# A change to a kernel

A Trainium2 kernel in raw Bass. Each change is traced through the code before it is run; then its result is given, and at the end why.

## The inputs

From the reference program:

~~~python
kernel_name = 'mk_vit_tower_postln_d2_tok_img768_r4_273c7a'
~~~

The reference program's inputs, by name, type and shape:

~~~text
x: float32 [32, 3, 64, 64]
L0_tok_W_proj: float32 [192, 768]
L0_tok_b_proj: float32 [192]
L0_tok_g_in: float32 [768]
L0_tok_g_out: float32 [192]
L0_attn_Wq: float32 [192, 192]
L0_attn_bq: float32 [192]
L0_attn_Wk: float32 [192, 192]
L0_attn_bk: float32 [192]
L0_attn_Wv: float32 [192, 192]
L0_attn_bv: float32 [192]
L0_attn_Aq: float32 [2, 192]
L0_attn_Bq: float32 [192, 2]
L0_attn_Ak: float32 [2, 192]
L0_attn_Bk: float32 [192, 2]
L0_attn_Av: float32 [2, 192]
L0_attn_Bv: float32 [192, 2]
L0_attn_Wo: float32 [192, 192]
L0_attn_bo: float32 [192]
L0_attn_Wg: float32 [8, 16]
L0_attn_bg: float32 [8]
L0_attn_gru_const: float32 [1, 12, 1, 1]
L0_attn_rel_embed: float32 [80, 12]
L0_ffn_ln_gamma: float32 [192]
L0_ffn_ln_beta: float32 [192]
L0_ffn_router_w: float32 [192, 8]
L0_ffn_w1: float32 [8, 192, 768]
L0_ffn_w2: float32 [8, 768, 192]
L1_attn_time_maa_x: float32 [1, 1, 192]
L1_attn_time_maa_w: float32 [1, 1, 192]
L1_attn_time_maa_k: float32 [1, 1, 192]
L1_attn_time_maa_v: float32 [1, 1, 192]
L1_attn_time_maa_r: float32 [1, 1, 192]
L1_attn_time_maa_g: float32 [1, 1, 192]
L1_attn_maa_w1: float32 [192, 160]
L1_attn_maa_w2: float32 [5, 32, 192]
L1_attn_time_decay: float32 [1, 1, 192]
L1_attn_decay_w1: float32 [192, 64]
L1_attn_decay_w2: float32 [64, 192]
L1_attn_lucid_temp: float32 [1, 12, 1, 1]
L1_attn_Wr: float32 [192, 192]
L1_attn_Wk: float32 [192, 192]
L1_attn_Wv: float32 [192, 192]
L1_attn_Wg: float32 [192, 192]
L1_attn_Wo: float32 [192, 192]
L1_attn_ln_w: float32 [192]
L1_attn_ln_b: float32 [192]
L1_ffn_gate_w: float32 [192, 8]
L1_ffn_gate_b: float32 [8]
L1_ffn_w1: float32 [8, 192, 768]
L1_ffn_b1: float32 [8, 768]
L1_ffn_w2: float32 [8, 768, 192]
L1_ffn_b2: float32 [8, 192]
~~~

## The kernel

This version passes the check below. Parts that the changes do not touch are left out, as marked.

~~~python
from contextlib import ExitStack
from itertools import chain, islice
import numpy as np
import concourse.bass as bass
from concourse import mybir
F32 = mybir.dt.float32
F32R = mybir.dt.float32r
I32 = mybir.dt.int32
U32 = mybir.dt.uint32
ALU = mybir.AluOpType
ACT = mybir.ActivationFunctionType
AX = mybir.AxisListType
BATCH, T, D, HEADS, HD = 32, 16, 192, 12, 16
# ... lines 14 to 20 stand in the diff
SYS = 96
W1COLS, W2COLS = 2 * DFF, FCH * D
RING = 2
# ... lines 24 to 28 left out
def _columns(*spec):
    at, out = 0, {}
    for name, width in spec:
        out[name] = (at, width)
        at += width
    return out, at
CONST, NCONST = _columns(
    ("ident", 128), ("shift", 128), ("cums", 256), ("headsum", 128), ("head8", 8), ("quad4", 4),
    ("head12", 24), ("off_pair", 32), ("even", 1), ("odd", 1), ("lower", 32), ("upper", 32),
    ("anti16", 128), ("iota8", 8), ("one", 1), ("neghalf", 1), ("eye16", 16))
ROW, NROW = _columns(
    ("b_proj", D), ("g_out", D), ("ln_gamma", D), ("ln_beta", D), ("ln_w", D), ("ln_b", D),
    ("gru", HEADS), ("lucid", HEADS), ("gate_b", NEXP), ("bg", 8))
TOKP, NTOKP = _columns(("w", PCH * D), ("gin", PCH))
ATT0, NATT0 = _columns(("wn", 2 * 3 * (D + 1)), ("wt", 2 * 3 * D), ("wo", 2 * D), ("wg", 16),
                       ("rel", T * HEADS))
ATT1, NATT1 = _columns(("maa_w1", 2 * 160), ("maa_w2", 2 * D), ("maa", 12), ("w4", 2 * 4 * D),
                       ("dw1", 2 * 64), ("dw2", D), ("wo", 2 * D), ("router", 16), ("gate", 16), ("b1", NEXP * FCH),
                       ("b2", D))
def vit_tower_kernel(nc, consts, rows, x_t, tok_pack, att0_pack, lora_pack, bias_pack, att1_pack, w1_l0, w2_l0, w1_l1, w2_l1,
                     p_dram, s_dram, out):
    ctx = ExitStack()
    with ctx:
        def sb(name, shape, dt=F32):
            return ctx.enter_context(nc.sbuf_tensor(name, shape, dt))
        def sem(name):
            return ctx.enter_context(nc.semaphore(name))
        bank = [ctx.enter_context(nc.psum_tensor(f"bank{i}", [128, 512], F32)) for i in range(8)]
        arena = sb("arena", [128, ARENA])
        used = [0, 0]
        def shared(layer, shape):
            n = int(np.prod(shape[1:]))
            at = used[layer]
            used[layer] += n
            assert used[layer] <= ARENA, (layer, used)
            names = " ".join(f"a{i}" for i in range(len(shape) - 1))
            ap = arena[0:shape[0], at:at + n]
# ... lines 66 to 72 stand in the diff
        lora = scratch[0:2, 2, NTOKP:NTOKP + 3 * 2 * D]
        con = sb("con", [128, NCONST])
        row = sb("row", [128, NROW])
# ... lines 76 to 80 left out
        w2 = sb("w2", [128, NEXP, W2COLS])
        def c(name, p=128):
            a, n = CONST[name]
            return con[0:p, a:a + n]
# ... lines 85 to 96 left out
        b64 = scratch[:, 2, NTOKP + 6 * D:NTOKP + 9 * D].rearrange("p (j n) -> p j n", j=3)
# ... lines 98 to 109 left out
        b2 = col(att1, ATT1, "b2", 8)
# ... lines 111 to 113 left out
        h3 = h0
        acc = sb("acc", [128, TILES, D])
        pre = sb("pre", [128, TILES, D])
        xffn = pre
# ... lines 118 to 121 left out
        f0 = [sb(f"f0_{n}", [128, HALVES, HT]) for n in ("att", "ffn")] * 2
        f1 = [sb(f"f1_{n}", [128, HALVES, HT]) for n in ("att", "ffn")] * 2
        def expanded(n):
            half = scratch[:, n // 2, (n % 2) * 1536:(n % 2 + 1) * 1536]
# ... lines 126 to 128 left out
        x_hi = sb("x_hi", [128, HALVES, HT], F32R)
        x_lo = sb("x_lo", [128, HALVES, HT], F32R)
        x_tail = sb("x_tail", [128, HALVES, HT], F32R)
# ... lines 132 to 134 left out
        wgsum = sb("wgsum", [128, 2, 2])
        wgx = shared(0, [128, 2, HEADS, 2])
        bgs = sb("bgs", [128, 2])
# ... lines 138 to 144 stand in the diff
        prob = shared(0, [128, 2, HEADS, 32])
        smax = sb("smax", [128, 2, HEADS])
        atr = sb("atr", [128, 2, 3, 128])
        vx, ptr = vx1, atr
        ct0 = sb("ct0", [128, HT])
        ct1 = sb("ct1", [128, HT])
        lg = sb("lg", [128, 2, NEXP])
# ... lines 152 to 155 left out
        hot = sb("hot", [128, 2, 2, NEXP])
        gts = sb("gts", [128, TILES, NEXP])
        gts_t = sb("gts_t", [8, 2, 128])
        hid = scratch[:, 2, :].rearrange("p (a j n) -> p a j n", a=2, j=FCH)
# ... lines 160 to 171 left out
        sysm_all = sb("sysm", [128, 2, T, T + HD])
        cs0 = scratch[:, 1, 0:2 * HT].rearrange("p (i d k) -> p i d k", i=2, d=2)
        cs1 = scratch[0:D1, 1, 2 * HT:4 * HT].rearrange("p (i d k) -> p i d k", i=2, d=2)
# ... lines 175 to 187 left out
        amix = sb("amix", [128, 2, HEADS, 32])
        gram = [[acc[:, 2 * s:2 * s + 2].rearrange("p a n -> p (a n)").rearrange("p (h k) -> p h k", h=HEADS),
                 pre[:, 2 * s:2 * s + 2].rearrange("p a n -> p (a n)").rearrange("p (h k) -> p h k", h=HEADS)]
                for s in range(HALVES)]
        pv = shared(1, [128, 2, HEADS, T + HD])
        pmat = pv[:, :, :, 0:T]
        temp = sb("temp", [128, 3, HEADS])
        sysm = sysm_all[0:SYS]
        prod = arena[0:SYS, PROD_AT:PROD_AT + 2 * T * (T + HD)].rearrange("p (i t k) -> p i t k", i=2, t=T)
        piv = sb("piv", [SYS, 2])
        gsum = sb("gsum", [128, 24])
        gsq = scratch[:, 1, 0:2 * D].rearrange("p (a n) -> p a n", a=2)
        names = """ld_const ld_row ld_tok ld_att0 ld_att1 st_out
            wtok_scaled xsq_ready tok_y tok_ss y_ready y_sq2 h0_ready wo_read wo1_read g_raw
# ... lines 202 to 204 left out
            x_ready ff_tr ff_ft x_hi_ready x_lo_ready w1_hi_ready w1_lo_ready ff_lg top_in top_exp gts_ready gt_tr gt_ev b2_mm acc_init
            h_mm h_act y_mm y_act acc_add
# ... lines 207 to 212 left out
        S = {n: sem(n) for n in names}
        ld_x = [sem(f"ld_x{ch}") for ch in range(PCH)]
        ld_w1 = [sem(f"ld_w1_{slot}") for slot in range(RING)]
        ld_w2 = [[sem(f"ld_w2_{l}_{e}") for e in range(NEXP)] for l in range(2)]
        uses = [(l, s, e) for l in range(2) for s in range(HALVES) for e in range(NEXP)]
# ... lines 218 to 223 stand in the diff
            for j in quadrants:
                for b in range(4):
                    copy(dst[32 * j:32 * j + 32, b::4, :, j, :], src[32 * b:32 * b + 32, :, :, j, :]).then_inc(done, 1)
        def after_banks(s):
            return (bx, by, bz) if s else (bank[0], bank[1], bank[2])
# ... lines 229 to 234 left out
        def run(*steps):
            for _ in chain(*steps):
                pass
        def weave(order, **steps):
            for name in order:
                next(steps[name], None)
            for rest in steps.values():
                for _ in rest:
                    pass
# ... lines 244 to 254 stand in the diff
            shape[axis] = n
            return a.broadcast_to(shape)
        @block.sync
        def _(sp):
# ... lines 259 to 263 left out
            for e in range(NEXP):
                sp.dma_start(w2[:, e, :], w2_l0[e]).then_inc(ld_w2[0][e], 16)
            for s in range(HALVES):
# ... lines 267 to 271 left out
                for i in range(2):
                    src = p_dram[2 * s + i].rearrange("h (b t) k -> (h b) t k", t=T)
                    sp.dma_start(sysm[:, i], src).then_inc(S["ld_g"], 16)
# ... lines 275 to 279 left out
                for i in range(2):
                    sp.dma_start(vals[:, i].rearrange("p (h k) -> p h k", h=HEADS),
# ... lines 282 to 289 left out
        def _(pe):
            mm = nc.tensor.matmul
            def tokens():
                pe.wait_ge(S["ld_const"], 16)
                pe.wait_ge(S["wtok_scaled"], 1)
                for ch in range(PCH):
                    pe.wait_ge(ld_x[ch], 16)
                    for t in range(TILES):
                        last = mm(bank[t][:, 0:D], xt[:, ch, t * 128:(t + 1) * 128], wtok[:, ch, :],
# ... lines 299 to 301 left out
                for t in range(TILES):
                    for ch in range(PCH):
                        last = mm(bank[4][:, t:t + 1], xsq[:, ch, t * 128:(t + 1) * 128], c("one"),
                                  start=ch == 0, stop=ch == PCH - 1)
                last.then_inc(S["tok_ss"], 1)
            def composites():
                pe.wait_ge(S["ld_att0"], 48)
                for j in range(3):
                    mm(bank[5 + j][:, 0:D], lora_w[:, j, 0, 0:128], lora_w[:, j, 1, :], start=True, stop=True)
                    last = mm(bank[5 + j][0:D1, D:2 * D], lora_w[:, j, 0, 128:D], lora_w[:, j, 1, :],
# ... lines 312 to 314 left out
                for j in range(3):
                    for e0, e1, o in ((0, 128, 0), (128, D + 1, D)):
                        mm(bank[5 + j][0:e1 - e0, o:o + D], wn[:, 0, j, e0:e1], wt[:, 0, j, :],
                           start=True, stop=False)
                        last = mm(bank[5 + j][0:e1 - e0, o:o + D], wn[0:D1, 1, j, e0:e1], wt[0:D1, 1, j, :],
# ... lines 320 to 322 left out
                mm(bank[0][:, 0:T * HEADS], c("anti16", T), rel[0:T, :], start=True, stop=True).then_inc(S["posb_mm"], 1)
            def transpose_half(src, s, dst):
                for i in range(2):
                    t = 2 * s + i
                    nc.tensor.transpose(dst[:, i * 128:(i + 1) * 128], src[:, t, 0:128], c("ident"))
                    tail = src[:, t, 128:D]
                    last = nc.tensor.transpose(dst[0:D1, HT + i * 128:HT + (i + 1) * 128], tail, c("ident"))
                return last
            def attention0(s):
# ... lines 332 to 338 stand in the diff
                pe.wait_ge(S["ones_set"], 2)
                fa, fb = f0[0][:, s, :], f1[0][0:D1 + 1, s, :]
# ... lines 341 to 355 left out
                for i, bk in enumerate((by, bz)):
# ... lines 357 to 368 left out
                for i, bk in enumerate((bx, by)):
                    pe.wait_ge(S["p_ready"], 2 * s + i + 1)
                    p = prob[:, i].rearrange("p h k -> p (h k)")
                    for g in range(3):
                        last = nc.tensor.transpose(bk[:, g * 128:(g + 1) * 128], p[:, g * 128:(g + 1) * 128], c("ident"))
# ... lines 374 to 390 left out
                    last = mm(o, ct1[0:D1 + 1, i * 128:(i + 1) * 128], wo0[0:D1 + 1, 1, :], start=False, stop=True)
                last.then_inc(S["a0_wo"], 1)
# ... lines 393 to 433 stand in the diff
                    mm(o, hi[:, j:j + 128], x_lo[:, s, :], start=False, stop=False)
                    j += DFF
                    mm(o, hi[:, j:j + 128], x_tail[:, s, :], start=False, stop=False)
                    last = mm(o, lo[0:D1, j:j + 128], x_tail[0:D1, s, :], start=False, stop=True)
                last.then_inc(S["h_mm"], 1)
            def down(l, s, e, i):
                n = (2 * l + s) * NEXP + e
                pe.wait_ge(ld_w2[l][e], 16)
                pe.wait_ge(S["h_act"], 3 * (n + 1))
# ... lines 443 to 445 left out
                for j in range(FCH):
                    last = mm(bank[4][:, i * D:(i + 1) * D], hid[:, n % 2, j, i * 128:(i + 1) * 128],
                              w[:, j, :], start=j == 0, stop=j == FCH - 1)
# ... lines 449 to 455 stand in the diff
                        for jp in range(3):
                            up(l, s, e, jp)
                            yield
                    if e:
                        for i in range(2):
                            down(l, s, e - 1, i)
                            yield
            def pre1(s):
# ... lines 464 to 479 left out
                for n, m in enumerate(MIX_ORDER):
# ... lines 481 to 530 left out
                for i, bk in enumerate((bz, bx)):
# ... lines 532 to 544 left out
                for i, banks in enumerate(((bx, by), (bz, bx))):
# ... lines 546 to 552 left out
                for i, bk in enumerate((by, bx)):
                    pe.wait_ge(S["a_mix"], 2 * s + i + 1)
                    a = amix[:, i].rearrange("p h k -> p (h k)")
                    for g in range(3):
                        last = nc.tensor.transpose(bk[:, g * 128:(g + 1) * 128], a[:, g * 128:(g + 1) * 128], c("ident"))
# ... lines 558 to 568 left out
            def post1(s):
                pa, pb, pc = after_banks(s)
                pe.wait_ge(S["at_ready"], 2 * (s + 1))
                pe.wait_ge(S["x_placed"], 16 * (s + 1))
                for i in range(2):
                    for b in range(4):
                        n = 4 * i + b
                        for g in range(3):
                            last = mm(pc[32 * b:32 * b + 32, i * D + g * 64:i * D + (g + 1) * 64],
                                      atr[:, i, g, 32 * b:32 * b + 32], vx1[:, n, g].rearrange("p h k -> p (h k)"),
                                      start=True, stop=True)
                last.then_inc(S["a1_y"], 1)
                yield
                pe.wait_ge(S["gn_ready"], s + 1)
                transpose_half(gsq, 0, pa).then_inc(S["a1_ytr"], 1)
                yield
                pe.wait_ge(S["yt_ready"], 2 * (s + 1))
                for i in range(2):
                    o = pc[:, i * D:(i + 1) * D]
                    mm(o, ct0[:, i * 128:(i + 1) * 128], wo1[:, 0, :], start=True, stop=False)
                    last = mm(o, ct1[0:D1, i * 128:(i + 1) * 128], wo1[0:D1, 1, :], start=False, stop=True)
                last.then_inc(S["a1_wo"], 1)
# ... lines 591 to 603 stand in the diff
            def link(ins):
                count[0] += 1
                ins.then_inc(S["act_chain"], 1)
                act.wait_ge(S["act_chain"], count[0])
# ... lines 608 to 622 left out
            def copy_ft(n, s, src, ready, got, inc, full=False):
                act.wait_ge(S[ready], got)
                f(f0[n][:, s, :], src[:, 0:HT], ACT.Copy).then_inc(S[inc], 1)
                f(f1[n][0:D1, s, :], src[0:D1, HT:2 * HT], ACT.Copy).then_inc(S[inc], 1)
                if full:
                    f(f1[n][D1:128, s, :], src[0:D1, HT:2 * HT], ACT.Copy).then_inc(S[inc], 1)
            def attention0(s):
                copy_ft(0, s, bx, "a0_tr", s + 1, "a0_ft")
                yield
                act.wait_ge(S["a0_q"], s + 1)
                f(q0, by[:, 0:HT], ACT.Copy).then_inc(S["q_ready"], 1)
                f(q1, by[0:D1, HT:], ACT.Copy).then_inc(S["q_ready"], 1)
                act.wait_ge(S["gate_in"], s + 1)
                f(vals[:].rearrange("p i k -> p (i k)"), bx[:, 0:2 * D], ACT.Copy).then_inc(S["v_out"], 1)
                g = gates0[:].rearrange("p i h a -> p (i h a)")
                f(g, g, ACT.Exp, scale=-1.0).then_inc(S["gate_exp"], 1)
                yield
                act.wait_ge(S["v_out"], s + 1)
                act.wait_ge(S["vx_zero"], 1)
                place(lambda o, x: f(o, x, ACT.Copy), vx, (0, 1), S["v_placed"])
                yield
                for i in range(2):
                    act.wait_ge(S["s_shift"], 2 * s + i + 1)
                    p = prob[:, i].rearrange("p h k -> p (h k)")
                    f(p, p, ACT.Exp).then_inc(S["s_exp"], 1)
                yield
                for i, bk in enumerate((bx, by)):
                    act.wait_ge(S["a0_pt"], 2 * s + i + 1)
                    f(ptr[:, i].rearrange("p g k -> p (g k)"), bk[:, 0:384], ACT.Copy).then_inc(S["pt_ready"], 1)
                    yield
                act.wait_ge(S["a0_ctx"], s + 1)
                f(ct0[:], bz[:, 0:HT], ACT.Copy).then_inc(S["ct_ready"], 1)
                f(ct1[0:D1, :], bz[0:D1, HT:], ACT.Copy).then_inc(S["ct_ready"], 1)
                yield
# ... lines 657 to 681 stand in the diff
                else:
                    for a in range(2):
                        j = 2 * jp + a
                        ins = f(hid[:, m % 2, j, :], src[:, a * HT:(a + 1) * HT], ACT.Gelu,
                                bias=b1[:, e * FCH + j:e * FCH + j + 1])
                    ins.then_inc(S["h_act"], 1)
# ... lines 688 to 692 left out
            def split_w1(m):
                if m < len(uses):
                    act.wait_ge(ld_w1[m % RING], 16 * (m // RING + 1))
                    if m >= RING:
                        act.wait_ge(S["h_mm"], 3 * (m - RING + 1))
# ... lines 698 to 703 stand in the diff
                for i in range(2):
                    ins = f(ysc[:, m % 2, i, :], bank[4][:, i * D:(i + 1) * D], ACT.Copy,
                            scale=gts[:, 2 * s + i, e:e + 1])
                ins.then_inc(S["y_act"], 1)
# ... lines 708 to 714 stand in the diff
                        for jp in range(3):
                            up(l, s, e, jp)
                            if jp == 2:
                                split_w1(m + RING)
                                fetch_w1(m + RING + 1)
                            yield
                    if e:
                        yield
                        down(l, s, e - 1)
                        yield
# ... lines 725 to 728 left out
            def pre1(s):
                copy_ft(2, s, bx, "a1_tr", s + 1, "a1_ft")
                act.wait_ge(S["a1_dx"], s + 1)
                f(dx0[:], by[:, 0:HT], ACT.Copy).then_inc(S["a1_ft"], 1)
                f(dx1[:], by[0:D1, HT:], ACT.Copy).then_inc(S["a1_ft"], 1)
# ... lines 734 to 741 left out
                link(f(kt0, bz[:, 0:HT], ACT.Copy))
                link(f(kt1, bz[0:D1, HT:], ACT.Copy))
# ... lines 744 to 747 left out
                f(pv[:, :, :, T:], by[:, 0:2 * D].rearrange("p (i h k) -> p i h k", i=2, h=HEADS), ACT.Copy)\
# ... lines 749 to 758 left out
                f(rt0, bz[:, 0:HT], ACT.Copy)
                f(rt1, bz[0:D1, HT:], ACT.Copy).then_inc(S["rk_ready"], 1)
# ... lines 761 to 766 left out
                for kind, (d, sc) in enumerate(((0, 1.0), (1, -1.0), (0, -1.0), (1, 1.0))):
# ... lines 768 to 773 left out
                for i, bk in enumerate((by, bx)):
                    act.wait_ge(S["a1_at"], 2 * s + i + 1)
                    f(atr[:, i].rearrange("p g k -> p (g k)"), bk[:, 0:384], ACT.Copy).then_inc(S["at_ready"], 1)
# ... lines 777 to 780 left out
            def post1(s):
                pa, pb, pc = after_banks(s)
                act.wait_ge(S["ld_s"], 32 * (s + 1))
                place(lambda o, x: f(o, x, ACT.Copy), vx1, (0, 1), S["x_placed"])
                act.wait_ge(S["y_in"], s + 1)
                f(gsq[:].rearrange("p i k -> p (i k)"), pre[:, 2 * s:2 * s + 2, :].rearrange("p i k -> p (i k)"),
                  ACT.Square).then_inc(S["y_sq"], 1)
                act.wait_ge(S["gn_var"], s + 1)
                f(gsum[:], gsum[:], ACT.Sqrt).then_inc(S["gn_std"], 1)
                yield
                act.wait_ge(S["a1_ytr"], s + 1)
                f(ct0[:], pa[:, 0:HT], ACT.Copy).then_inc(S["yt_ready"], 1)
                f(ct1[0:D1, :], pa[0:D1, HT:], ACT.Copy).then_inc(S["yt_ready"], 1)
                yield
                yield
            loads()
            tokens()
            temperature()
# ... lines 799 to 811 stand in the diff
            count = [0]
            def link(ins):
                count[0] += 1
                ins.then_inc(S["dve_chain"], 1)
                dve.wait_ge(S["dve_chain"], count[0])
            def flat(ap):
                return ap.rearrange("p a b -> p (a b)")
            def inv_sqrt(name, n):
                q = order.index(name)
                dve.wait_ge(S["rstd_ready"], q + 1)
                return rstd[:, q % 2, 0:n]
            def ask(name, src, scale, eps):
                q = order.index(name)
                n = width.get(name, 2)
                v.tensor_scalar(var_in[:, q % 2, 0:n], src, scale, eps, ALU.mult, ALU.add).then_inc(S["var_ready"], 1)
            def layer_norm(name, s, src, dst, ready=None):
                for i in range(2):
                    link(v.bn_stats(stats[:, 2 * s + i, :], src[:, 2 * s + i, :]))
# ... lines 830 to 832 left out
                for i in range(2):
                    ins = v.tensor_scalar(dst[:, 2 * s + i, :], src[:, 2 * s + i, :], mv[:, 2 * s + i, 0:1],
                                          rs[:, i:i + 1], ALU.subtract, ALU.mult)
# ... lines 836 to 840 left out
            def tokens():
# ... lines 842 to 844 left out
                ask("tok1", bank[4][:, 0:4], 1.0 / PATCH_DIM, RMS_EPS)
# ... lines 846 to 848 left out
                for t in range(TILES):
                    v.scalar_tensor_tensor(h0[:, t, :], bank[t][:, 0:D], rs[:, t:t + 1],
# ... lines 851 to 859 left out
            def composites():
                dve.wait_ge(S["ld_att0"], 48)
                dve.wait_ge(S["lora_mm"], 1)
                for j in range(3):
                    v.scalar_tensor_tensor(wn[:, 0, j, 0:D], bank[5 + j][:, 0:D], 0.5, wn[:, 0, j, 0:D],
                                           ALU.mult, ALU.add)
                    ins = v.scalar_tensor_tensor(wn[0:D1, 1, j, 0:D], bank[5 + j][0:D1, D:2 * D], 0.5,
# ... lines 867 to 873 left out
                for ch in range(2):
                    link(v.tensor_tensor(wgx[:, ch], bc(wgsum[:, ch, :], 1, HEADS),
                                         bc(c("head12")[:, ch * HEADS:(ch + 1) * HEADS], 2, 2), ALU.mult))
                link(v.tensor_scalar(temp[:, 1, :], r("lucid"), -1.0, None, ALU.mult))
                v.tensor_tensor(temp[:, 0, :], r("lucid"), temp[:, 1, :], ALU.max).then_inc(S["temp_in"], 1)
                for j in range(3):
                    dve.wait_ge(S["comp_mm"], j + 1)
                    sc = HD ** -0.5 if j == 0 else 1.0
                    link(v.tensor_scalar(cw0[:, j, :], bank[5 + j][:, 0:D], sc, None, ALU.mult))
                    link(v.tensor_scalar(cw1[0:D1 + 1, j, :], bank[5 + j][0:D1 + 1, D:2 * D], sc, None, ALU.mult))
# ... lines 884 to 886 left out
                v.tensor_copy(posb[:], bank[0][:, 0:T * HEADS].rearrange("p (k h) -> p k h", h=HEADS))\
# ... lines 888 to 891 left out
            def attention0(s):
# ... lines 893 to 913 left out
                for i in range(2):
                    p = prob[:, i]
                    dve.wait_ge(S["a0_s"], 2 * s + i + 1)
                    link(v.tensor_tensor(p, (by, bz)[i][:, 0:384].rearrange("p (h k) -> p h k", h=HEADS),
                                         bc(c("off_pair"), 1, HEADS), ALU.add))
# ... lines 919 to 921 left out
                    v.tensor_tensor(p, p, bc(smax[:, i], 2, 32), ALU.subtract).then_inc(S["s_shift"], 1)
# ... lines 923 to 930 left out
                v.tensor_tensor(pre[:, a, :], bx[:, 0:2 * D].rearrange("p (i k) -> p i k", i=2), h0[:, a, :],
                                ALU.add).then_inc(S["wo_read"], 1)
                dve.wait_ge(S["wo_read"], s + 1)
                layer_norm(f"a0_{s}", s, pre, h1)
                layer_norm(f"f0_{s}", s, h1, xffn)
                link(v.tensor_tensor(xffn[:, a, :], xffn[:, a, :], bc(r("ln_gamma"), 1, 2), ALU.mult))
                v.tensor_tensor(xffn[:, a, :], xffn[:, a, :], bc(r("ln_beta"), 1, 2), ALU.add)\
# ... lines 938 to 946 stand in the diff
                    link(v.tensor_tensor(lg[:], src, bc(r("gate_b"), 1, 2), ALU.add))
                for i in range(2):
# ... lines 949 to 958 stand in the diff
                link(v.tensor_scalar(topd[:, :, 2:3], topd[:, :, 1:2], 1.0, None, ALU.add))
                link(v.reciprocal(topd[:, :, 2:3], topd[:, :, 2:3]))
                link(v.tensor_tensor(topd[:, :, 1:2], topd[:, :, 1:2], topd[:, :, 2:3], ALU.mult))
                for k in range(2):
                    link(v.tensor_tensor(hot[:, k], bc(c("iota8"), 1, 2), topf[:, :, k:k + 1].broadcast_to([128, 2, NEXP]),
                                         ALU.is_equal))
                    link(v.tensor_tensor(hot[:, k], hot[:, k],
                                         topd[:, :, 2 - k:3 - k].broadcast_to([128, 2, NEXP]), ALU.mult))
                a = slice(2 * s, 2 * s + 2)
                v.tensor_tensor(gts[:, a, :], hot[:, 0], hot[:, 1], ALU.add).then_inc(S["gts_ready"], 1)
                if l == 0:
                    v.tensor_scalar(acc[:, a, :], h1[:, a, :], 2.0, None, ALU.mult).then_inc(S["acc_init"], 1)
# ... lines 971 to 977 stand in the diff
                dve.wait_ge(S["ld_att1"], 16)
                dve.wait_ge(S["a1_ft"], 4 * (s + 1))
# ... lines 980 to 983 left out
                for n, m in enumerate(MIX_ORDER):
# ... lines 985 to 1005 left out
                for i, bk in enumerate((bz, bx)):
                    dve.wait_ge(S["a1_gram"], 2 * s + i + 1)
                    link(v.tensor_tensor(gram[s][i], bk[:, 0:384].rearrange("p (h k) -> p h k", h=HEADS),
# ... lines 1009 to 1011 left out
                for i in range(2):
                    dve.wait_ge(S["gram_exp"], 2 * s + i + 1)
                    link(v.scalar_tensor_tensor(pmat[:, i], gram[s][i][:, :, 0:T], c("even"),
                                                bc(c("eye16"), 1, HEADS), ALU.mult, ALU.add))
# ... lines 1016 to 1025 left out
                for ex, rt, kt in ((ex0, rt0, kt0), (ex1, rt1, kt1)):
                    for m, op in enumerate((rt, kt)):
# ... lines 1028 to 1037 left out
                for i, banks in enumerate(((bx, by), (bz, bx))):
# ... lines 1039 to 1046 left out
            def solve(s):
                dve.wait_ge(S["ld_g"], 32 * (s + 1))
                W = T + HD
                for k in range(T):
# ... lines 1051 to 1058 left out
                    link(v.tensor_tensor(sysm[:, :, k + 1:T, k + 1:W], sysm[:, :, k + 1:T, k + 1:W], pr, ALU.subtract))
                    yield
                for k in range(T - 1, 0, -1):
                    pr = prod[:, :, 0:k, T:W]
                    link(v.tensor_tensor(pr, bc(sysm[:, :, 0:k, k], 3, HD), bc(sysm[:, :, k, T:W], 2, k), ALU.mult))
                    ins = v.tensor_tensor(sysm[:, :, 0:k, T:W], sysm[:, :, 0:k, T:W], pr, ALU.subtract)
# ... lines 1065 to 1068 left out
            def experts_done(name, n, s, dst, ready):
                dve.wait_ge(S["acc_add"], NEXP * (n + 1))
                layer_norm(name, s, acc, dst, ready)
            def post1(s):
                a = slice(2 * s, 2 * s + 2)
                pa, pb, pc = after_banks(s)
                dve.wait_ge(S["ld_s"], 32 * (s + 1))
                place(v.tensor_copy, vx1, (2, 3), S["x_placed"])
                dve.wait_ge(S["a1_y"], s + 1)
                y = pc[:, 0:2 * D].rearrange("p (n k) -> p n k", k=HD)
                yc = pre[:, a, :].rearrange("p i (h k) -> p (i h) k", k=HD)
                link(v.tensor_reduce(gsum[:], y, AX.X, ALU.add))
                link(v.tensor_scalar(gsum[:], gsum[:], 1.0 / HD, None, ALU.mult))
                v.tensor_tensor(yc, y, bc(gsum[:], 2, HD), ALU.subtract).then_inc(S["y_in"], 1)
                yield
                dve.wait_ge(S["y_sq"], s + 1)
                link(v.tensor_reduce(gsum[:], gsq[:].rearrange("p i (h k) -> p (i h) k", k=HD), AX.X, ALU.add))
                v.tensor_scalar(gsum[:], gsum[:], 1.0 / HD, GN_EPS, ALU.mult, ALU.add).then_inc(S["gn_var"], 1)
                dve.wait_ge(S["gn_std"], s + 1)
                link(v.reciprocal(gsum[:], gsum[:]))
                link(v.tensor_tensor(yc, yc, bc(gsum[:], 2, HD), ALU.mult))
                link(v.tensor_tensor(pre[:, a, :], pre[:, a, :], bc(r("ln_w"), 1, 2), ALU.mult))
                link(v.tensor_tensor(pre[:, a, :], pre[:, a, :], bc(r("ln_b"), 1, 2), ALU.add))
                dve.wait_ge(S["g_ready"], s + 1)
                v.tensor_tensor(gsq[:], pre[:, a, :], sg[:], ALU.mult).then_inc(S["gn_ready"], 1)
                yield
                dve.wait_ge(S["a1_wo"], s + 1)
                v.tensor_tensor(pre[:, a, :], pc[:, 0:2 * D].rearrange("p (i k) -> p i k", i=2), h2[:, a, :],
                                ALU.add).then_inc(S["wo1_read"], 1)
                dve.wait_ge(S["wo1_read"], s + 1)
                layer_norm(f"h3_{s}", s, pre, h3, "h3_ready")
                yield
            v.memset(f1[0][D1:D1 + 1, :, :], 1.0).then_inc(S["ones_set"], 1)
# ... lines 1102 to 1104 left out
            attention0(0)
            run(route(0, 0))
            attention0(1)
            run(route(0, 1))
            experts_done("h2_0", 0, 0, h2, "h2_ready")
            dve.wait_ge(S["amix_zero"], 1)
            v.memset(t1[64:65, :], 1.0).then_inc(S["t1_ones"], 1)
# ... lines 1112 to 1121 stand in the diff
            g = nc.gpsimd
            def power(name):
                q, n = order.index(name), width.get(name, 2)
# ... lines 1125 to 1127 left out
            def low_w1(m):
                if m < len(uses):
                    pool.wait_ge(S["w1_hi_ready"], m + 1)
                    w = w1[:, m % RING, :]
                    g.tensor_tensor(w1_lo[:, m % RING, :], w, w1_hi[:, m % RING, :].bitcast(F32), ALU.subtract)\
                        .then_inc(S["w1_lo_ready"], 1)
            def add_experts(l, s, first=0, end=NEXP):
                a = slice(2 * s, 2 * s + 2)
                for e in range(first, end):
                    m = (2 * l + s) * NEXP + e
                    if e == 0:
                        low_w1(m + RING)
                    if e < NEXP - 1:
                        low_w1(m + RING + 1)
                    pool.wait_ge(S["y_act"], m + 1)
                    if e == 0:
                        pool.wait_ge(S["acc_init"], 2 * l + s + 1)
                    else:
                        pool.wait_ge(S["acc_add"], m)
                    g.tensor_tensor(acc[:, a, :], acc[:, a, :], ysc[:, m % 2], ALU.add).then_inc(S["acc_add"], 1)
# ... lines 1148 to 1157 left out
            def mixes(s, first=0, end=MIX):
                for n, m in list(enumerate(MIX_ORDER))[first:end]:
                    pool.wait_ge(S["a1_xd"], MIX * s + n + 1)
                    g.tensor_tensor(xc0[:, m, :], xc0[:, m, :], f0[2][:, s, :], ALU.add)
                    g.tensor_tensor(xc1[:, m, :], xc1[:, m, :], f1[2][0:D1, s, :], ALU.add).then_inc(S["xc_ready"], 1)
            g.memset(amix[:], 0.0).then_inc(S["amix_zero"], 1)
            g.memset(vx1[:], 0.0).then_inc(S["vx_zero"], 1)
            pool.wait_ge(S["ld_const"], 16)
            power("tok1")
            power("tok2")
            low_w1(0)
# ... lines 1169 to 1182 stand in the diff
            expand_decayed(0)
            add_experts(0, 1, first=n[2])
# ... lines 1185 to 1196 stand in the diff
            power("out_0")
            add_experts(1, 1)
            power("out_1")
def _constants():
# ... lines 1201 to 1211 left out
    head24 = np.concatenate([p[:, None] // HD == np.arange(HEADS)[None, :],
                             8 + p[:, None] // HD == np.arange(HEADS)[None, :]], 1)
    anti = a == T - 1 - b % T
    parts = {
        "ident": np.eye(128), "shift": shift, "cums": -np.concatenate([cf, cb], 1), "headsum": same,
        "head8": p[:, None] // HD == np.arange(8)[None, :], "quad4": p[:, None] // 32 == np.arange(4)[None, :],
# ... lines 1218 to 1220 left out
        "neghalf": np.full((128, 1), -0.5), "eye16": tok == np.arange(T)[None, :]}
# ... lines 1222 to 1238 left out
def _second_weights(w2):
    return np.ascontiguousarray(w2.reshape(NEXP, FCH, 128, D).transpose(0, 2, 1, 3).reshape(NEXP, 128, -1))
def kernel(**inputs):
# ... lines 1242 to 1281 left out
    scratch = [nc.dram_tensor("p_scratch", (TILES, HEADS, 128, T + HD), F32, kind="Internal").ap(),
               nc.dram_tensor("s_scratch", (TILES, HEADS, 128, HD), F32, kind="Internal").ap()]
# ... lines 1284 to 1287 left out
~~~

## The check

Each version is built for the chip and then run in the instruction-level simulator with its race detector on. The run must end, and the outputs must be finite and agree with the reference within bounds. A version can fail by a data race, a semaphore race, a deadlock, NaN or inf, wrong values, a read of memory that it has not written, or a refusal by the build. The simulator fills memory that was never written with NaN and refuses most reads of bytes that still belong to an earlier tile.

## Change 1, to the kernel above

~~~diff
--- before.py
+++ after.py
@@ -14,7 +14,7 @@
 TOK = BATCH * T
 TILES, HALVES = TOK // 128, 2
 HT = TOK // HALVES
-BLK = HT // 32
+B4 = HT // 32
 PATCH_DIM, PCH = 768, 6
 NEXP, DFF, FCH = 8, 768, 6
 D1 = D - 128
@@ -66,7 +66,7 @@
             if len(shape) == 2:
                 return ap
             return ap.rearrange(f"p ({names}) -> p {names}", **{f"a{i}": k for i, k in enumerate(shape[1:])})
-        scratch = sb("scratch", [128, 3, BLK * HEADS * 32])
+        scratch = sb("scratch", [128, 3, B4 * HEADS * 32])
         xt = scratch[:, 0, :].rearrange("p (c n) -> p c n", c=PCH)
         xsq = scratch[:, 1, :].rearrange("p (c n) -> p c n", c=PCH)
         tokp = scratch[:, 2, 0:NTOKP]
@@ -138,7 +138,7 @@
         posb = shared(0, [128, T, HEADS])
         q0 = shared(0, [128, HT])
         q1 = shared(0, [D1, HT])
-        vx1 = sb("vx1", [128, BLK, 3, 4, HD])
+        vx1 = sb("vx1", [128, B4, 3, 4, HD])
         gates0 = shared(0, [128, 2, HEADS, 2])
         gate = shared(0, [128, 2, HEADS])
         gbias = shared(0, [128, 2, HEADS, T])
@@ -218,6 +218,8 @@
         order = ["tok1", "tok2", "a0_0", "f0_0", "a0_1", "f0_1", "h2_0", "h2_1", "h3_0",
                  "h3_1", "out_0", "out_1"]
         width = {"tok1": 4, "tok2": 4}
+        HB = 3
+        br = bank[3]
         bx, by, bz = bank[5], bank[6], bank[7]
         def place(copy, dst, quadrants, done):
             src = vals[:].rearrange("p i (g j k) -> p i g j k", g=3, j=4)
@@ -244,11 +246,14 @@
         block = ctx.enter_context(nc.Block())
         def spread(counts):
             return "".join("p" + "x" * n for n in counts)
-        def experts_behind(counts):
-            return max(0, (sum(counts) - 3) // 5)
-        attention0_gaps = (1, 3, 3, 3, 1, 1, 1, 6, 1, 0)
-        pre1_gaps = (2, 1, 1, 1, 2, 1, 1, 5, 0, 8, 2, 2, 1, 0)
-        late_gaps = (1, 1, 2, 8, 2, 2, 1, 8, 2, 2, 3, 1)
+        def experts_before(order, step):
+            at = [i for i, name in enumerate(order) if name == "p"][step - 1]
+            return max(0, (order[:at].count("x") - 3) // 5)
+        order_00 = "a" + "xx" + "a" + spread((1, 3, 3, 3, 1, 1, 1, 6, 1, 1, 0))
+        order_01 = spread((2, 1, 1, 1, 2, 1, 1, 5, 0, 8, 2, 2, 1, 0))
+        late_head = "apapapa"
+        order_10 = "ap" + "xx" + "a" + "xx" + "a" + spread((1, 1, 1, 4, 0, 7, 2, 2, 1, 6, 2, 2, 3, 0))
+        order_11 = "a" + "xxx" + "a" + "xxx" + "a"
         def bc(ap, axis, n):
             a = ap.unsqueeze(axis)
             shape = list(a.shape)
@@ -332,7 +337,7 @@
                 pe.wait_ge(S["h0_ready"], s + 1)
                 pe.wait_ge(S["comp_ready"], 1)
                 if s:
-                    pe.wait_ge(S["acc_init"], s)
+                    pe.wait_ge(S["wo_read"], s)
                 transpose_half(h0, s, bx).then_inc(S["a0_tr"], 1)
                 yield
                 pe.wait_ge(S["a0_ft"], 2 * (s + 1))
@@ -393,41 +398,44 @@
                 yield
             def route(l, s):
                 n = 2 * l + s
-                pa, pb, pc = after_banks(1 if l == 0 else s)
                 if l == 0:
                     pe.wait_ge(S["x_ready"], s + 1)
                 else:
                     pe.wait_ge(S["h3_ready"], s + 1)
+                if n:
+                    pe.wait_ge(S["acc_init"], n)
                 if n == 0:
                     pe.wait_ge(S["ld_att1"], 16)
-                transpose_half(xffn if l == 0 else h3, s, pb).then_inc(S["ff_tr"], 1)
-                yield
-                pe.wait_ge(S["ff_ft"], 3 * (n + 1))
-                for i in range(2):
-                    o = pc[:, i * NEXP:(i + 1) * NEXP]
+                transpose_half(xffn if l == 0 else h3, s, br).then_inc(S["ff_tr"], 1)
+                yield
+                pe.wait_ge(S["x_hi_ready"], n + 1)
+                for i in range(2):
+                    o = br[:, i * NEXP:(i + 1) * NEXP]
                     mm(o, f0[1 + 2 * l][:, s, i * 128:(i + 1) * 128], router[l][:, 0, :], start=True, stop=False)
                     last = mm(o, f1[1 + 2 * l][0:D1, s, i * 128:(i + 1) * 128], router[l][0:D1, 1, :],
                               start=False, stop=True)
                 last.then_inc(S["ff_lg"], 1)
                 yield
+                yield
                 if l:
                     pe.wait_ge(S["gts_ready"], n + 1)
                     for i in range(2):
-                        last = nc.tensor.transpose(pa[0:NEXP, i * 128:(i + 1) * 128], gts[:, 2 * s + i, :], c("ident"))
+                        last = nc.tensor.transpose(br[0:NEXP, i * 128:(i + 1) * 128], gts[:, 2 * s + i, :], c("ident"))
                     last.then_inc(S["gt_tr"], 1)
                     pe.wait_ge(S["gt_ev"], s + 1)
                     for i in range(2):
-                        last = mm(pb[:, i * D:(i + 1) * D], gts_t[:, i, :], b2, start=True, stop=True)
+                        last = mm(br[:, i * D:(i + 1) * D], gts_t[:, i, :], b2, start=True, stop=True)
                     last.then_inc(S["b2_mm"], 1)
+                    yield
             def up(l, s, e, jp):
                 m = (2 * l + s) * NEXP + e
                 n = m * 3 + jp
                 pe.wait_ge(S["w1_lo_ready"], m + 1)
-                if n >= 4:
-                    pe.wait_ge(S["h_act"], n - 3)
+                if n >= HB:
+                    pe.wait_ge(S["h_act"], n - HB + 1)
                 hi, lo = w1_hi[:, m % RING, :], w1_lo[:, m % RING, :]
                 for a in range(2):
-                    o = bank[n % 4][:, a * HT:(a + 1) * HT]
+                    o = bank[n % HB][:, a * HT:(a + 1) * HT]
                     j = (2 * jp + a) * 128
                     mm(o, hi[:, j:j + 128], x_hi[:, s, :], start=True, stop=False)
                     mm(o, lo[:, j:j + 128], x_hi[:, s, :], start=False, stop=False)
@@ -449,7 +457,6 @@
                 if i:
                     last.then_inc(S["y_mm"], 1)
             def experts(l, s):
-                pe.wait_ge(S["acc_init"], 2 * l + s + 1)
                 pe.wait_ge(S["x_lo_ready"], 2 * l + s + 1)
                 for e in range(NEXP + 1):
                     if e < NEXP:
@@ -591,13 +598,16 @@
                 yield
             tokens()
             composites()
-            run(attention0(0), route(0, 0))
-            weave(spread(attention0_gaps), x=experts(0, 0), p=chain(attention0(1), route(0, 1)))
-            weave(spread(pre1_gaps), x=experts(0, 1), p=pre1(0))
+            first = route(0, 0)
+            run(attention0(0), islice(first, 1))
+            weave(order_00, a=first, x=experts(0, 0), p=chain(attention0(1), route(0, 1)))
+            weave(order_01, x=experts(0, 1), p=pre1(0))
             second = pre1(1)
-            weave("apapapapapap", a=chain(post1(0), route(1, 0)), p=islice(second, 6))
-            weave(spread(late_gaps), x=experts(1, 0), p=chain(second, post1(1), route(1, 1)))
-            run(experts(1, 1))
+            first = route(1, 0)
+            weave(late_head, a=chain(post1(0), islice(first, 1)), p=islice(second, 3))
+            last = route(1, 1)
+            weave(order_10, a=first, x=experts(1, 0), p=chain(second, post1(1), islice(last, 1)))
+            weave(order_11, a=last, x=experts(1, 1))
         @block.scalar
         def _(act):
             count = [0]
@@ -657,25 +667,26 @@
                 yield
             def route(l, s):
                 n = 2 * l + s
-                pa, pb, pc = after_banks(1 if l == 0 else s)
-                copy_ft(1 + 2 * l, s, pb, "ff_tr", n + 1, "ff_ft", full=True)
-                f(x_hi[:, s, :], pb[:, 0:HT], ACT.Copy)
-                f(x_tail[0:D1, s, :], pb[0:D1, HT:], ACT.Copy)
-                f(x_tail[D1:128, s, :], pb[0:D1, HT:], ACT.Copy).then_inc(S["x_hi_ready"], 1)
+                copy_ft(1 + 2 * l, s, br, "ff_tr", n + 1, "ff_ft", full=True)
+                f(x_hi[:, s, :], br[:, 0:HT], ACT.Copy)
+                f(x_tail[0:D1, s, :], br[0:D1, HT:], ACT.Copy)
+                f(x_tail[D1:128, s, :], br[0:D1, HT:], ACT.Copy).then_inc(S["x_hi_ready"], 1)
+                yield
                 yield
                 act.wait_ge(S["top_in"], n + 1)
                 f(topd[:, :, 1:2], topd[:, :, 0:1], ACT.Exp).then_inc(S["top_exp"], 1)
                 yield
                 if l:
                     act.wait_ge(S["gt_tr"], s + 1)
-                    f(gts_t[:].rearrange("p i k -> p (i k)"), pa[0:NEXP, 0:256], ACT.Copy).then_inc(S["gt_ev"], 1)
+                    f(gts_t[:].rearrange("p i k -> p (i k)"), br[0:NEXP, 0:256], ACT.Copy).then_inc(S["gt_ev"], 1)
+                    yield
             def up(l, s, e, jp):
                 m = (2 * l + s) * NEXP + e
                 n = m * 3 + jp
                 if m >= 2:
                     act.wait_ge(S["y_mm"], m - 1)
                 act.wait_ge(S["h_mm"], n + 1)
-                src = bank[n % 4]
+                src = bank[n % HB]
                 if l == 0:
                     f(hid[:, m % 2, 2 * jp:2 * jp + 2, :].rearrange("p j n -> p (j n)"), src[:], ACT.Silu)\
                         .then_inc(S["h_act"], 1)
@@ -698,6 +709,8 @@
                     f(w1_hi[:, m % RING, :], w1[:, m % RING, :], ACT.Copy).then_inc(S["w1_hi_ready"], 1)
             def down(l, s, e):
                 m = (2 * l + s) * NEXP + e
+                if e == 0:
+                    act.wait_ge(S["gts_ready"], 2 * l + s + 1)
                 act.wait_ge(S["y_mm"], m + 1)
                 if m >= 2:
                     act.wait_ge(S["acc_add"], m - 1)
@@ -708,7 +721,6 @@
                 if l == 0 and s == 1:
                     act.dma_start(w2[:, e, :], w2_l1[e]).then_inc(ld_w2[1][e], 16)
             def experts(l, s):
-                act.wait_ge(S["gts_ready"], 2 * l + s + 1)
                 for e in range(NEXP + 1):
                     if e < NEXP:
                         m = (2 * l + s) * NEXP + e
@@ -799,13 +811,16 @@
             split_w1(0)
             split_w1(1)
             fetch_w1(2)
-            run(attention0(0), route(0, 0))
-            weave(spread(attention0_gaps), x=experts(0, 0), p=chain(attention0(1), route(0, 1)))
-            weave(spread(pre1_gaps), x=experts(0, 1), p=pre1(0))
+            first = route(0, 0)
+            run(attention0(0), islice(first, 1))
+            weave(order_00, a=first, x=experts(0, 0), p=chain(attention0(1), route(0, 1)))
+            weave(order_01, x=experts(0, 1), p=pre1(0))
             second = pre1(1)
-            weave("apapapapapap", a=chain(post1(0), route(1, 0)), p=islice(second, 6))
-            weave(spread(late_gaps), x=experts(1, 0), p=chain(second, post1(1), route(1, 1)))
-            run(experts(1, 1))
+            first = route(1, 0)
+            weave(late_head, a=chain(post1(0), islice(first, 1)), p=islice(second, 3))
+            last = route(1, 1)
+            weave(order_10, a=first, x=experts(1, 0), p=chain(second, post1(1), islice(last, 1)))
+            weave(order_11, a=last, x=experts(1, 1))
         @block.vector
         def _(dve):
             v = nc.vector
@@ -938,9 +953,13 @@
                     .then_inc(S["x_ready"], 1)
             def route(l, s):
                 n = 2 * l + s
-                pa, pb, pc = after_banks(1 if l == 0 else s)
+                dve.wait_ge(S["x_hi_ready"], n + 1)
+                v.tensor_tensor(x_lo[:, s, :], f0[1][:, s, :], x_hi[:, s, :].bitcast(F32), ALU.subtract)
+                v.tensor_tensor(x_tail[D1:128, s, :], f1[1][D1:128, s, :], x_tail[D1:128, s, :].bitcast(F32),
+                                ALU.subtract).then_inc(S["x_lo_ready"], 1)
+                yield
                 dve.wait_ge(S["ff_lg"], n + 1)
-                src = pc[:, 0:2 * NEXP].rearrange("p (i k) -> p i k", i=2)
+                src = br[:, 0:2 * NEXP].rearrange("p (i k) -> p i k", i=2)
                 if l == 0:
                     link(v.tensor_copy(lg[:], src))
                 else:
@@ -949,10 +968,6 @@
                     link(v.max(top[:, i, :], lg[:, i, :]))
                     link(v.max_index(topi[:, i, :], top[:, i, :], lg[:, i, :]))
                 v.tensor_tensor(topd[:, :, 0:1], top[:, :, 1:2], top[:, :, 0:1], ALU.subtract).then_inc(S["top_in"], 1)
-                dve.wait_ge(S["x_hi_ready"], n + 1)
-                v.tensor_tensor(x_lo[:, s, :], f0[1][:, s, :], x_hi[:, s, :].bitcast(F32), ALU.subtract)
-                v.tensor_tensor(x_tail[D1:128, s, :], f1[1][D1:128, s, :], x_tail[D1:128, s, :].bitcast(F32),
-                                ALU.subtract).then_inc(S["x_lo_ready"], 1)
                 yield
                 link(v.tensor_copy(topf[:], topi[:, :, 0:2]))
                 dve.wait_ge(S["top_exp"], n + 1)
@@ -971,7 +986,7 @@
                 else:
                     yield
                     dve.wait_ge(S["b2_mm"], s + 1)
-                    v.tensor_tensor(acc[:, a, :], pb[:, 0:2 * D].rearrange("p (i k) -> p i k", i=2), h3[:, a, :],
+                    v.tensor_tensor(acc[:, a, :], br[:, 0:2 * D].rearrange("p (i k) -> p i k", i=2), h3[:, a, :],
                                     ALU.add).then_inc(S["acc_init"], 1)
             def pre1(s):
                 fa, fb = f0[2][:, s, :], f1[2][0:D1, s, :]
@@ -1112,10 +1127,12 @@
             weave("p" * 10 + "sss" + "p" + "ssss" + "p", p=pre1(0), s=solve(0))
             experts_done("h2_1", 1, 1, h2, "h2_ready")
             second, solution = pre1(1), solve(1)
-            weave("aapappaaa", a=chain(post1(0), route(1, 0)), p=islice(second, 6))
+            weave("aapaappaaa", a=chain(post1(0), route(1, 0)), p=islice(second, 6))
             weave("p" * 4 + "sss" + "p" + "ssss" + "p", p=second, s=solution)
-            run(post1(1), route(1, 1))
+            last = route(1, 1)
+            run(post1(1), islice(last, 1))
             experts_done("out_0", 2, 0, pre, "out_ready")
+            run(last)
             experts_done("out_1", 3, 1, pre, "out_ready")
         @block.gpsimd
         def _(pool):
@@ -1169,14 +1186,14 @@
             low_w1(1)
             power("a0_0")
             power("f0_0")
-            n = experts_behind(attention0_gaps[:8])
+            n = experts_before(order_00, 9)
             add_experts(0, 0, end=n)
             power("a0_1")
             power("f0_1")
             add_experts(0, 0, first=n)
             power("h2_0")
             mixes(0)
-            n = [0, experts_behind(pre1_gaps[:8]), experts_behind(pre1_gaps[:10])]
+            n = [0, experts_before(order_01, 8), experts_before(order_01, 10)]
             add_experts(0, 1, end=n[1])
             expand_keys(0)
             add_experts(0, 1, first=n[1], end=n[2])
@@ -1185,12 +1202,12 @@
             power("h2_1")
             power("h3_0")
             mixes(1)
-            n = [0, experts_behind(late_gaps[:2]), experts_behind(late_gaps[:4])]
+            n = [0, experts_before(order_10, 4), experts_before(order_10, 7)]
             add_experts(1, 0, end=n[1])
             expand_keys(1)
             add_experts(1, 0, first=n[1], end=n[2])
             expand_decayed(1)
-            ahead = experts_behind(late_gaps[:11])
+            ahead = experts_before(order_10, 15)
             add_experts(1, 0, first=n[2], end=ahead)
             power("h3_1")
             add_experts(1, 0, first=ahead)
~~~

### Trace

1. Hunks in order.
   - BLK becomes B4, sizing `scratch` and `vx1`.
   - `HB = 3` and `br = bank[3]` are new.
   - The gap tuples become order strings, and `experts_before` is added.
   - PE: `attention0(1)` waits `wo_read` instead of `acc_init`. `route` moves to `br`, waits `acc_init` n, and reads the router inputs after `x_hi_ready`. The `up` ring uses banks 0..2. `experts` loses its `acc_init` wait.
   - ACT: `route` reads `br` and gains yields. The `gts_ready` wait moves to the first `down`.
   - DVE: x_lo/x_tail are computed first in `route`, and the late order changes.
   - Pool: the points where adds are split move.

2. Names. `experts_before` takes `order` as a parameter, shadowing the norm list only inside itself. `first` and `last` in the engine bodies are locals, and nested functions assign their own. B4 has the value BLK had (256/32 = 8). Unprinted uses of BLK cannot be seen, and none appears in the printed lines.

3. Bank 3. Does anything else still use it? `up` now writes `bank[n % HB]`, so banks 0..2. `after_banks` gives 0..2 or 5..7. Tokens read `bank[t]` for h0, which precedes `x_ready`. `pre1(0)` already ran beside a four-bank ring, so it could hardly have used bank 3. Its full lines are left out.

4. Order inside `br`.
   - The transposes are read by ACT six times, the last incrementing `x_hi_ready`. PE now waits `x_hi_ready, n + 1` before the router matmuls overwrite the bank. The old `ff_ft` wait would have left three ACT reads open, but it is gone.
   - The f0/f1 copies precede x_hi on ACT's strict FIFO, so they are covered.
   - DVE reads after `ff_lg`. The gate transpose waits `gts_ready`, the b2 matmuls wait `gt_ev`, and DVE reads after `b2_mm`.
   - The next route waits `acc_init` n: 1, 2, 3, incremented by DVE at the end of routes 0, 1, 2. Each bank reuse is ordered.

5. Ring of three. For n=3 the wait is `h_act` ≥ 1 and the bank is 0, last used by n=0. For n=47 it is ≥ 45 on bank 2, last used by 44. ACT reads `bank[n % HB]`, so the two sides match.

6. First `up` without `acc_init`. Bank 0 held posb, copied by DVE before `attention0(0)`. PE waits `x_lo_ready` ≥ 1, which DVE increments later after linked instructions. `hid` overlays lora and bias scratch. ACT's first write needs `h_mm` 1, which follows `x_lo_ready` and all the composites. That closes both.

7. `post1(0)` uses banks 0 and 2. The last `down(0,1,7)` waited `h_act` ≥ 48, so the ring is drained. `experts(1,0)` starts at n=48 (bank 0) after `x_lo_ready` 3, which follows `h3_ready`, which follows DVE's read of `pc`.

8. `attention0(1)` writes bx after `wo_read` ≥ 1, the increment of the DVE read of bx. The route no longer uses by/bz, so their last readers lie inside attention0(0)'s own chain.

9. Does the start of order_00 ("a xx a") deadlock? PE does router, up0, up1. These need `w1_lo_ready` 1 (`low_w1(0)`) and `x_lo_ready` 1, which DVE gives before waiting `ff_lg`. ACT does up0 and up1, then the exp on `top_in`. DVE then sets `gts_ready` 1, needed only at `down(0,0,0)`. No cycle.

10. Ninth p of order_00. ACT `attention0` has eight yields, so p9 is the copy step of `route(0,1)`. x before it is 2+19 = 21, giving n=3. ACT's down(2) is x18. Split of w1 use 5 is x16, so pool's `low_w1(5)` is met. PE's up at x19..21 is m=4, supplied by pool at m=1. Pool then reaches `power("a0_1")` and DVE can release p9. p10 is the router on PE and empty on ACT; p11 is the exp. The extra yields line up.

11. order_01. x before p8 is 9 → 1 expert; before p10 it is 14 → 2. Old values were 2 and 3, so pool waits for less before expanding. While pool is held at the first expand, lows reach m=11, enough through x16. Afterwards m=12 serves x19..21, and down(3) at x23 needs `acc_add` 10, already present.

12. Late head. DVE runs a1 a2 p1 a3 a4; a4 waits `x_hi_ready` 3, from ACT's a4 after its p1..p3. Could PE or ACT p3 need DVE's p2? DVE p1 waits `a1_ft`. The deciding lines of `pre1` are left out, so this cannot be settled. The old order already let a3 depend on PE's p2 with only DVE's p1 done, so the new requirement extends one step further.

13. order_10. Before its p4 x is 6 → 0; before p7 x is 11 → 1; before p15 x is 36 → 6.
   - Ups at x9..11 are m=18 and need `low_w1(18)`, issued after `expand_keys(1)`. The expand must therefore need nothing past second's step 8. The unprinted lines decide; the old split points fit that.
   - While held at expand_decayed, down(2) at x18 needs `acc_add` 17, met by one add.
   - With six adds, down(5) is x33, and ups at x34..36 use m=23, lowered at m=20. `power("h3_1")` is then reached before p15 blocks.

14. Middle of the late route. PE a7 waits `gts_ready` 3, which needs ACT's a6 exp, and only ups 0 and 1 precede that. Then ACT's a7 gives `gt_ev`, and DVE reads b2. No cycle.

15. Tail. DVE does x_lo for route(1,1), then `experts_done("out_0")` needing `acc_add` 24. All of experts(1,0) is issued inside order_10, and pool goes on to `power("out_0")`. In order_11, the exp waits for DVE's resumed route. Before it only three ups stand, with `x_lo_ready` 4 and `w1_lo` 25 present. The second three ups need 26, lowered at m=22.

16. Buffers at reuse. x_hi/x_lo half s at l=1 are rewritten after `ff_tr` of that route, behind all layer-0 matmuls on PE. gts half s is rewritten after `experts_done`. gts_t is rewritten after `gt_tr` 2, behind PE's read. These are ordered.

17. Forecast: no fault follows from printed lines. The riskiest access is PE's router write into `br` while ACT drains it, closed by `pe.wait_ge(S["x_hi_ready"], n + 1)`. The remaining risk is a deadlock in the late interleave with the unprinted `pre1` steps. A pass is expected.

Verdict before the run: it passes the check (chance of passing: 82 in 100).

### Result

The version passed the check.

## Why change 1 passed

A near version failed with a data race:

~~~text
PsumBankConflict: PSUM bank conflict (core 0): PE WRITE(bank3) and the earlier Activation READ(bank3) both use PSUM bank 3, partitions 0-31, and nothing orders them: the earlier instruction is Activation instruction #47 and engine PE is only synchronized with Activation instructions through #44.
Prior Instruction I-2547 : ACT Activation out=[dt.float32r@x_tail_set+32768:[[512, 64], [1, 256]]] in=[dt.float32@bank3_set+256:[[512, 64], [1, 256]], 0, 1, 0] func=ActivationFunctionType.Copy  update:S[x_hi_ready]++1
[cut]
~~~

From that version to this one:

~~~diff
--- before.py
+++ after.py
@@ -409,5 +409,5 @@
                 transpose_half(xffn if l == 0 else h3, s, br).then_inc(S["ff_tr"], 1)
                 yield
-                pe.wait_ge(S["ff_ft"], 3 * (n + 1))
+                pe.wait_ge(S["x_hi_ready"], n + 1)
                 for i in range(2):
                     o = br[:, i * NEXP:(i + 1) * NEXP]
@@ -1130,6 +1130,8 @@
             weave("aapaappaaa", a=chain(post1(0), route(1, 0)), p=islice(second, 6))
             weave("p" * 4 + "sss" + "p" + "ssss" + "p", p=second, s=solution)
-            run(post1(1), route(1, 1))
+            last = route(1, 1)
+            run(post1(1), islice(last, 1))
             experts_done("out_0", 2, 0, pre, "out_ready")
+            run(last)
             experts_done("out_1", 3, 1, pre, "out_ready")
         @block.gpsimd
~~~

The easiest place to break is the single router bank. Before the change, `route` transposed into `pb` and the router matmuls wrote `pc`, so `ff_ft` was enough. Now both use `br = bank[3]`.

ACT reads the transposes in that bank six times per route. Three copies raise `ff_ft`; the copies into `x_hi` and the two parts of `x_tail` follow, and only the last raises `x_hi_ready`. The changed line `pe.wait_ge(S["x_hi_ready"], n + 1)` holds the router matmuls until the sixth read has ended.

The near version kept `ff_ft, 3 * (n + 1)`. Its message fits: PE is synchronized through Activation #44, and the open read is #47, the copy that updates `x_hi_ready`. Counting back three instructions puts #44 at the last `ff_ft` copy.

The rule is in the message and in the Trainium skill's page on PSUM: two engines on one bank and quadrant must be ordered, whatever the columns. The skill page gives a collision as a hardware error with wrong reads, so the near version would likely harm a chip run (not run).

Later reuse of the bank is closed by `ff_lg`, `gts_ready`, `gt_tr`, `gt_ev`, `b2_mm`, and then by `acc_init` at `n` before the next transposes.

The trace in hindsight. The forecast was right. Steps 4 and 17 decided it: six ACT reads, three of them past `ff_ft`, closed by `x_hi_ready`.

Step 14 is false in "only ups 0 and 1 precede that". `order_10` begins "ap" + "xx" + "a", so one `second` step, its fourth, also precedes the exp, while DVE has done only three `second` steps before its top-k step.

The other counts hold on recount: 21, 9, 14, 6, 11 and 36 x steps give 3, 1, 2, 0, 1 and 6 experts.

Steps 3, 12 and 13 rested on left-out `pre1` or expand lines. The pass settles for the simulator that bank 3 is free there and that the interleave does not deadlock.

To carry over. When a change merges two PSUM tiles into one bank, list every read of the first tile and make the next writer wait on an increment that covers the last read, not on a semaphore that only counts the earlier copies.
